# A change to a kernel

A Trainium2 kernel in raw Bass for eight cores. Each change is traced through the code before it is run; then its result is given, and at the end why.

## The inputs

From the reference program:

~~~python
kernel_name = 'mk_decoder_preln_d2_seqx_r8_5ab0f9'
~~~

The reference program's inputs, by name, type and shape, before any split over the cores:

~~~text
x: float32 [2, 256, 512]
ctx_4096: float32 [2, 512, 512]
L0_attn_Wq: float32 [512, 512]
L0_attn_bq: float32 [512]
L0_attn_Wk: float32 [256, 512]
L0_attn_bk: float32 [256]
L0_attn_Wv: float32 [256, 512]
L0_attn_bv: float32 [256]
L0_xattn_x1_scale: float32 [1]
L0_xattn_x1_zp: float32 [1]
L0_xattn_x2_scale: float32 [1]
L0_xattn_x2_zp: float32 [1]
L0_ffn_W: float32 [512, 512]
L0_ffn_b: float32 [512]
L1_attn_w_qkv: float32 [1536, 512]
L1_attn_b_qkv: float32 [1536]
L1_attn_w_out: float32 [512, 512]
L1_attn_b_out: float32 [512]
L1_xattn_Wq: float32 [512, 4096]
L1_xattn_Wk: float32 [512, 1024]
L1_xattn_Wv: float32 [512, 1024]
L1_xattn_Wo: float32 [4096, 512]
L1_xattn_q_norm_w: float32 [128]
L1_xattn_k_norm_w: float32 [128]
L1_ffn_base_W: float32 [512, 512]
L1_ffn_base_b: float32 [512]
L1_ffn_router_W: float32 [15, 512]
L1_ffn_router_b: float32 [15]
L1_ffn_A: float32 [8, 16, 512]
L1_ffn_B: float32 [8, 512, 16]
L1_ffn_expert_map: int32 [15]
~~~

## The kernel

This version passes the check below. Parts that the changes do not touch are left out, as marked.

~~~python
from contextlib import ExitStack
import numpy as np
import concourse.bass as bass
from concourse import mybir
F32 = mybir.dt.float32
BF16 = mybir.dt.bfloat16
I32 = mybir.dt.int32
ALU = mybir.AluOpType
ACT = mybir.ActivationFunctionType
AX = mybir.AxisListType
CORES = 8
P = 128
D = 512
# ... lines 14 to 20 left out
ROWS = SEQ // PER_BATCH
# ... lines 22 to 32 left out
KVH = 8
GQ = 4
# ... lines 35 to 40 left out
PIECE = 1024
PIECES = 10
STAGES = 4
KNS = 3
STEP = 256
EXT = 64
KHI, KLO, QLO, ALI, MAX, MSK = 0, HD, 2 * HD, 3 * HD, 3 * HD + 3, 3 * HD + 5
HALF = P // 2
VW = 32
def self_order(na, extras):
    order = []
    split_at = 0 if na > 1 else 1
    def parts(item):
        return [("part", item, c) for c in range(C)]
# ... lines 55 to 133 left out
A1_PADS = {("turn_q", 0): 2, ("max", 0, 0): 4, ("part", ("project", 2, 0), 0): 3, ("turn_q", 1): 1, ("max", 1, 0): 3}
# ... lines 135 to 148 left out
KVSEQ = [i for items in STRETCHES for i in items]
def decoder_program(nc, x, m0_scales, ctx_n, ctx_t, a0_w, a0_b, wkv, f0_w, f0_b, a1_w, a1_b, a1_wo, a1_bo,
                    x1_wq, x1_wo, x1_qn, x1_kn, f1_w, f1_b, f1_ar, f1_rb, f1_bt, f1_map, own, out):
# ... lines 152 to 154 left out
    def sem(name):
        return ctx.enter_context(nc.semaphore(name))
    with ctx:
# ... lines 158 to 173 left out
        lnrs = sb("lnrs", [P, T])
        lnve = sb("lnve", [P, T])
        neghalf = sb("neghalf", [P, 4])
        tabled = sb("tabled", [P, 1])
        fb = sb("fb", [P, D])
        boutb = sb("boutb", [P, D])
        colb = sb("colb", [P, D])
        HIGH = sb("HIGH", [P, PIECES * PIECE], BF16)
        LOW = sb("LOW", [P, PIECES * PIECE], BF16)
        CXTH, CXTL = (w[:, 0:2 * PIECE].rearrange("p (c n) -> p c n", c=C) for w in (HIGH, LOW))
        WH, WL = (w[:, 2 * PIECE:].rearrange("p (m c n) -> p m c n", m=2, c=C)[:, ::-1] for w in (HIGH, LOW))
        late = HIGH[:].bitcast(F32)
        F1T = late[:, 0:C * D].rearrange("p (c d) -> p c d", c=C)
        AR = late[:, C * D:C * D + C * (P + ROUTES)].rearrange("p (c d) -> p c d", c=C)
# ... lines 188 to 193 stand in the diff
                  for n in (0, 1))
        KTH, KTL = (kv[:, n * part:(n + 1) * part].bitcast(BF16).rearrange("p (h k) -> p h k", h=KVH) for n in (2, 3))
        W0 = kv[:, 0:2 * C * D].rearrange("p (s c m f) -> p s c m f", s=2, c=C, m=4)
        CXN = kv[:, 4096:4096 + CT * D]
        STG = kv[:, 6144:6144 + STAGES * PIECE].rearrange("p (s n) -> p s n", s=STAGES)
        FW = kv[:, 10240:10240 + C * D]
        room = sb("room", [P, ROOM])
        at = [0]
        def take(n):
            at[0] += n
            return room[:, at[0] - n:at[0]]
        W1 = take(G * C * 3 * P).rearrange("p (s c m f) -> p s c m f", s=G, c=C, m=3)
        WO = take(G * D).rearrange("p (g o) -> p g o", g=G)
        brow = take(G * 3 * P)
        nat_at = at[0]
        nat = take(2 * 4 * T * P)
        NAT = nat.rearrange("p (s m n) -> p s m n", s=2, m=4)
        KE = take(2 * T * HG * EXT // 2).bitcast(BF16).rearrange("p (s t e) -> p s t e", s=2, t=T)
        QE = take(2 * T * HG * EXT // 2).bitcast(BF16).rearrange("p (s t e) -> p s t e", s=2, t=T)
        KR = take(2 * 512).bitcast(BF16).rearrange("p (s n) -> p s n", s=2)
        QR = take(2 * 512).bitcast(BF16).rearrange("p (s n) -> p s n", s=2)
        VX = take(3 * T * HG * VW).rearrange("p (s a e) -> p s a e", s=3, e=VW)
        WID = 3 * P
        pe32 = take(RING * 2 * WID)
        PE32 = pe32.rearrange("p (r h k) -> p r h k", r=RING, h=2)
        quant = take(T * D)
        OTS = quant[:, 0:HG // 4 * T * P]
        SET = C * 3 * P
        W1P = [w.bitcast(BF16).rearrange("p (a n) -> p a n", a=2)
               for w in (take(SET), *(room[:, n * SET:(n + 1) * SET] for n in range(G - 1)))]
        att = take(G * T * P)
        ATT = att.rearrange("p (g n) -> p g n", g=G)
        CXQ = att.bitcast(BF16).rearrange("p (k d) -> p k d", k=CT)
        AT = take(T * P).rearrange("p (t f) -> p t f", t=T)
# ... lines 228 to 232 left out
        KN = nat[:, 0:KNS * D].rearrange("p (s d) -> p s d", s=KNS)
        SQJ = nat[:, KNS * D:KNS * D + 4 * P].rearrange("p (s d) -> p s d", s=4)
        used = at[0]
        at[0] = 0
        WQ = take(2 * C * D)
        WO1 = take(GQ * D)
        assert at[0] <= G * C * 3 * P
        at[0] = G * C * 3 * P
        wo_more = take(GQ * D)
        PX = take(2 * KEYS).rearrange("p (j k) -> p j k", j=2)
        assert at[0] <= nat_at
        at[0] = nat_at + 2 * 4 * T * P
        wq_more, wo_last = take(C * D), take(GQ * D)
        PXH, PXL = (take(2 * KEYS).bitcast(BF16).rearrange("p (s j k) -> p s j k", s=2, j=2) for _ in range(2))
# ... lines 247 to 259 stand in the diff
        posk = sb("posk", [P, T])
        albf = sb("albf", [P, 1, T * HG])
        albb = sb("albb", [P, 3, T * HG], BF16)
        qs = sb("qs", [P, 4])
        qsr = sb("qsr", [P, 2])
        qc = sb("qc", [P, 4])
        qa = sb("qa", [P, T])
        qb = sb("qb", [P, T])
        rowc = sb("rowc", [P, T])
        wab = sb("wab", [P, 1])
        wsc = sb("wsc", [P, 2])
        msq = sb("msq", [P, T])
        mab = sb("mab", [P, T])
        rrs = sb("rrs", [P, T])
        amx = sb("amx", [P, T])
# ... lines 275 to 292 left out
        HALVES = [(slice(i * ROWS, (i + 1) * ROWS), slice(i * D // 2, (i + 1) * D // 2)) for i in range(2)]
# ... lines 294 to 313 left out
        acc = ctx.enter_context(nc.psum_tensor("acc", [P, 1024], F32))
        OB = [acc[:, 0:512], acc[:, 512:1024]]
        RB = [TB[0][:], TB[1][:], OB[0], OB[1]]
# ... lines 317 to 328 left out
        m0_affine, m0_shift, m0_q, m0_turned, m0_xqt_a, m0_xqt_d, m0_rows, m0_prod, m0_y = (sem(f"m0_{n}") for n in (
            "affine", "shift", "quantised", "turned", "xqt_act", "xqt_dve", "rowsum", "product", "y"))
        f0_ms, f0_rms, f0_ready, f0_scaled, f0_q, f0_turned, f0_xqt_a, f0_xqt_d, f0_prod, f0_y, f0_gelu, f0_x = (
            sem(f"f0_{n}") for n in ("meansq", "rms", "scales", "scaled", "quantised", "turned", "xqt_act", "xqt_dve", "product", "y",
                                     "gelu", "added"))
        kv_proj, kv_nat, kv_ss, kv_eps, kv_r, kv_kn, kv_turned, kv_kth, kv_ktl, kv_vlow = (sem(f"kv_{n}") for n in (
            "proj", "natural", "squares", "plus_eps", "rms", "normed", "turned", "kt_high", "kt_low", "v_low"))
        cv_proj, cv_high, cv_low = (sem(f"ctx_v_{n}") for n in ("proj", "high", "low"))
        table_in = sem("table_loaded")
        xt_high, xt_low, own_mm, xts_ready, w1_high, w1_low = (sem(n) for n in (
            "xt_high", "xt_low", "own_rows", "xts_ready", "a1_w_high", "a1_w_low"))
        wq_in = [sem(f"wq_in{i}") for i in range(3)]
        wo_in = [sem(f"wo_in{i}") for i in range(3)]
        q_proj, q_nat, q_ss, q_eps, q_fac, q_turned, q_high, q_low = (sem(f"q_{n}") for n in (
            "proj", "natural", "squares", "plus_eps", "factor", "turned", "high", "low"))
# ... lines 344 to 349 stand in the diff
         g_out) = (sem(f"f1_{n}") for n in ("turned", "xt", "logits", "logits_max", "exps", "sel", "sel_turned",
                                            "selT", "w", "wexp", "h", "hT", "y", "oexp", "out"))
        class Steps:
            def __init__(self, eng, s):
                self.eng, self.s, self.n = eng, s, 0
            def __call__(self, ins):
                self.mark(ins)
                self.wait()
            def mark(self, ins):
                self.n += 1
                ins.then_inc(self.s, 1)
            def wait(self):
                self.eng.wait_ge(self.s, self.n)
        class Count:
            def __init__(self, s, base, n):
# ... lines 365 to 367 left out
        class SelfAttention:
            def __init__(self, n, na, extras, pads, before=None):
# ... lines 370 to 373 left out
                ends = {"b_in": 16, "proj": T * sets, "nat": T * sets, "high": 2 * sets + G, "low": sets + G,
                        "turned": sets + 2 * G, "out_act": G, "out_dve": sets + G, "scores": 7 * G, "max": 3 * G,
                        "msplit": G, "exps": 4 * G, "pv": 2 * G, "gathered": G, "o_turned": G, "o": G, "done": G,
# ... lines 377 to 381 left out
                (self.proj, self.nat, self.high, self.low, self.turned, self.out_act, self.out_dve, self.scores,
                 self.max, self.msplit, self.exps, self.pv, self.gathered, self.o_turned, self.o, self.done, self.att_turned,
                 self.att, self.y, self.b_in) = (self.counts[w] for w in (
                     "proj", "nat", "high", "low", "turned", "out_act", "out_dve", "scores", "max", "msplit",
                     "exps", "pv", "gathered", "o_turned", "o", "done", "att_turned", "att", "y", "b_in"))
                kinds = ("turn_k", "turn_q", "turn_m", "turn_o", "turn_att", "colsum", "weight_sum")
                filled = [i[1] if i[0] == "part" else i for i in self.order
                          if i[0] in kinds or (i[0] == "part" and i[2] == 0)]
                self.in_acc = {}
                for i, item in enumerate(self.order):
                    if item[0] == "part" and item[2] == 0:
                        at_ = [o for o in self.order[:i] if o[0] == "exp"][-1:]
                        if at_ and at_[0][2] == 2:
                            self.in_acc[item[1]] = at_[0][1]
# ... lines 396 to 398 left out
                self.highs = [i for i in self.order for _ in range(2 if i[0] == "keys" else 1)
# ... lines 400 to 404 left out
            def home(self, item):
                if item in self.in_acc:
                    return OB[(self.in_acc[item] + 1) % 2]
                return TB[self.bank(item)][:]
            def filled_ahead(self, g):
                return [i for i, at_ in self.in_acc.items() if at_ == g - 1]
# ... lines 411 to 420 left out
            def emptied(self, item):
# ... lines 422 to 429 left out
                if item[0] == "key":
                    return kv_nat, PROJ.index(("proj_k", item[1])) + 1
# ... lines 432 to 438 left out
        PROJ = [i for i in KVSEQ if i[0].startswith("proj")]
        at_inside = len([i for items in STRETCHES[:4] for i in items if i in PROJ])
        PROJ[at_inside:at_inside] = [("proj_k", n) for n in KEYS_INSIDE]
        PROJ_V = [i for i in PROJ if i[0] == "proj_v"]
# ... lines 443 to 446 left out
        def triangles(blocks, mask, n):
            for i in range(2):
                part = slice(i * HALF, (i + 1) * HALF)
                mm = nc.tensor.matmul(blocks[part, :, part], identb[part, part],
                                      mask[part, part].unsqueeze(1).to_broadcast([HALF, n, HALF]), start=False, stop=True)
            return mm
        def self_pe(pe, s):
            na = s.na
            def acc_free(item):
# ... lines 456 to 458 left out
                elif s is a1:
                    pe.wait_ge(*kv_emptied(kv_last(3, 4)))
            def ring_free(item):
# ... lines 462 to 464 left out
                elif s is a1:
# ... lines 466 to 474 left out
            spare = OB[1] if s is a0 else S[3]
            for item in s.order:
                kind = item[0]
                if s is a1 and item == ("max", 0, 1):
                    spare = OB[1]
# ... lines 480 to 482 left out
                if kind == "part":
                    _, filled, c = item
# ... lines 485 to 487 left out
                    if filled[0] == "project":
                        _, st, t = filled
                        nw = na + 2
                        if s is a0:
# ... lines 492 to 508 left out
                    if c == C - 1:
                        mm.then_inc({"project": s.proj.sem, "value": cv_proj, "key": kv_proj}[filled[0]], 1)
# ... lines 511 to 526 left out
                elif kind == "max":
                    _, g, r = item
# ... lines 529 to 537 left out
                    for i in range(n):
                        o = (i + (0 if r == 0 else 2 * (r - 1))) * 2 * P
                        for kt in range(w // P):
                            for half, bank in enumerate(banks):
                                rows = slice(half * EXT, (half + 1) * EXT)
# ... lines 543 to 549 left out
                elif kind == "exp":
                    _, g, r = item
# ... lines 552 to 558 left out
                    for n, (kt, qt) in enumerate(((0, 0), (0, 1), (1, 1))):
                        for hh, bank in enumerate(banks):
                            rows = slice(hh * EXT, (hh + 1) * EXT)
# ... lines 562 to 566 left out
                elif kind == "pv":
                    _, g, half = item
# ... lines 569 to 575 left out
                    if s is a1 and half == 0 and g < 2:
# ... lines 577 to 579 left out
                    for kt in range(T):
                        for j in range(4):
                            r, hh = 2 * half + j // 2, j % 2
                            o = kt * 2 * P
                            mm = nc.tensor.matmul(OB[g % 2][j * VW:(j + 1) * VW, cols + kt * P:cols + T * P],
# ... lines 585 to 588 left out
                elif kind == "turn_o":
# ... lines 590 to 597 left out
                    spare = OB[g % 2]
# ... lines 599 to 605 left out
                elif kind == "out":
                    _, g, t = item
# ... lines 608 to 625 left out
        def split_high(act, n):
            act.wait_ge(piece_in[n % STAGES], 16 * (n // STAGES + 1))
            nc.scalar.copy(HIGH[:, n * PIECE:(n + 1) * PIECE], STG[:, n % STAGES, :]).then_inc(piece_high, 1)
        def split_low(pool, n):
            pool.wait_ge(piece_high, n + 1)
            for o in range(0, PIECE, STEP):
                at_ = slice(n * PIECE + o, n * PIECE + o + STEP)
                sub = nc.gpsimd.tensor_tensor(LOW[:, at_], STG[:, n % STAGES, o:o + STEP], HIGH[:, at_], ALU.subtract)
            sub.then_inc(piece_low, 1)
        def load_table(function):
            nc.scalar.activation(tabled[:], neghalf[:, 0:1], function).then_inc(table_in, 1)
        def weights_high(act, n):
# ... lines 638 to 640 left out
            nc.scalar.copy(W1P[n][:, 0], W1[:, n].rearrange("p c m f -> p (c m f)")).then_inc(w1_high, 1)
        def weights_low(pool, n):
            pool.wait_ge(w1_high, n + 1)
            w = W1[:, n].rearrange("p c m f -> p (c m f)")
            for o in range(0, C * 3 * P, STEP):
                sub = nc.gpsimd.tensor_tensor(W1P[n][:, 1, o:o + STEP], w[:, o:o + STEP], W1P[n][:, 0, o:o + STEP],
                                              ALU.subtract)
            sub.then_inc(w1_low, 1)
        def self_act(act, s, scale):
            na = s.na
            for item in s.order:
                kind = item[0]
                if kind == "keys":
# ... lines 654 to 657 left out
                    nc.scalar.copy(rows_of(KE[:, st % 2], 0, 2),
# ... lines 659 to 662 left out
                    nc.scalar.copy(VX[:, st % 3, :, 0:HD], heads(NAT[:, st % 2, 1])).then_inc(s.high.sem, 1)
# ... lines 664 to 670 left out
                elif kind == "turn_q":
                    n = item[1]
                    act.wait_ge(*s.turned(s.turned_at(item)))
                    nc.scalar.copy(QR[:, n % 2, :], TBb[s.bank(item)]).then_inc(s.out_act.sem, 1)
                elif kind == "exp":
                    _, g, r = item
# ... lines 677 to 682 left out
                elif kind == "gather":
# ... lines 684 to 687 left out
                    nc.scalar.copy(OTS[:], OB[g % 2]).then_inc(s.gathered.sem, 1)
                elif kind == "turn_att":
                    g = item[1]
                    act.wait_ge(*s.att_turned(g + 1))
                    nc.scalar.copy(ATT[:, g, :], TB[s.bank(item)][:, 0:T * P]).then_inc(s.att.sem, 1)
# ... lines 693 to 708 left out
        def self_pool(pool, s):
            na = s.na
            for item in s.order:
# ... lines 712 to 717 left out
                elif item == ("quantise_ctx", 0):
                    pool.wait_ge(ctx_in, 16)
                    pool.wait_ge(qs_ready, 1)
                    for o in range(0, CT * D, 2 * STEP):
                        quantised = nc.gpsimd.tensor_scalar(CXN[:, o:o + 2 * STEP], CXN[:, o:o + 2 * STEP], qsr[:, 1:2],
                                                            qs[:, 3:4], ALU.mult, ALU.add)
                    quantised.then_inc(ctx_q, 1)
                elif item == ("quantise_w", 2):
# ... lines 726 to 728 left out
                    for o in range(0, C * D, 2 * STEP):
                        shifted = nc.gpsimd.tensor_scalar(quantised[:, o:o + 2 * STEP], FW[:, o:o + 2 * STEP], 1.0, -ROUND,
                                                          ALU.mult, ALU.add)
                    shifted.then_inc(w_q, 1)
                elif item == ("quantise_w", 0):
                    pool.wait_ge(small_evac, s.smalls.index(("weight_sum",)) + 1)
                    for o in range(0, C * D, 2 * STEP):
                        rounded = nc.gpsimd.tensor_scalar(FW[:, o:o + 2 * STEP], FW[:, o:o + 2 * STEP], wsc[:, 1:2], ROUND,
                                                          ALU.mult, ALU.add)
                    rounded.then_inc(w_q, 1)
        def self_dve(dve, s, scale, steps):
            na, nw = s.na, s.na + 2
            for item in s.order:
                kind = item[0]
                if kind == "project":
                    _, st, t = item
# ... lines 745 to 754 left out
                elif kind == "low_k":
                    st = item[1]
                    if s is a1:
# ... lines 758 to 761 left out
                    if s is a1:
                        steps.wait()
                    nc.vector.tensor_tensor(rows_of(KE[:, st % 2], KLO)[:, :, 0], heads(NAT[:, st % 2, 0]),
                                            rows_of(KE[:, st % 2], KHI)[:, :, 0], ALU.subtract).then_inc(s.low.sem, 1)
                elif kind == "low_q":
# ... lines 767 to 770 left out
                    nc.vector.scalar_tensor_tensor(out=rows_of(qe, QLO)[:, :, 0],
                                                   in0=heads(NAT[:, (g // na) % 2, s.queries_of(g)]), scalar=scale,
                                                   in1=rows_of(qe, 0)[:, :, 0], op0=ALU.mult, op1=ALU.subtract
# ... lines 774 to 779 left out
                elif kind == "max":
                    _, g, r = item
# ... lines 782 to 788 left out
                    if r == 2:
# ... lines 790 to 793 left out
                        nc.vector.tensor_tensor(rows[:, :, :, MAX + 1], nmax[:, g % 2], rows[:, :, :, MAX],
                                                ALU.subtract).then_inc(s.msplit.sem, 1)
                elif kind == "turn_o":
# ... lines 797 to 800 left out
                    if s is a1 and g > 0:
                        dve.wait_ge(*s.att_turned(g))
                    dst = AT if s is a1 else osc[:]
# ... lines 804 to 806 left out
                    if s is a0:
                        dve.wait_ge(*s.o(g + 1))
                        f0 = (g % na) * 2 * P + (g // na) * P
                        nc.vector.tensor_tensor(X[:, :, f0:f0 + P], X[:, :, f0:f0 + P], osc[:], ALU.add
                                                ).then_inc(s.done.sem, 1)
# ... lines 812 to 816 left out
                elif item == ("quantise_ctx", 2):
                    dve.wait_ge(ctx_q, 2)
                    nc.vector.tensor_scalar(CXQ[:].rearrange("p k d -> p (k d)"), CXN, ROUND + 255.0, ROUND + 128.0,
                                            ALU.min, ALU.subtract).then_inc(ctx_q, 1)
# ... lines 821 to 846 left out
        def project_chunk(bank, m, kt, half, c):
# ... lines 848 to 851 left out
            f = slice(half * 512, (half + 1) * 512)
# ... lines 853 to 857 left out
        def value_high(bank, kt, half):
            return nc.scalar.copy(VH[:, kt, half * 4:half * 4 + 4, :].rearrange("p h d -> p (h d)"), bank)
        def value_low(bank, kt, half):
            v = slice(half * 4, half * 4 + 4)
            return nc.vector.tensor_tensor(VL[:, kt, v, :].rearrange("p h d -> p (h d)"), bank,
                                           VH[:, kt, v, :].rearrange("p h d -> p (h d)"), ALU.subtract)
# ... lines 864 to 866 left out
        def kv_emptied(item):
            kind, n = item
            if kind == "proj_k":
                return kv_nat, PROJ.index(item) + 1
# ... lines 871 to 873 left out
        def kv_pe(pe, items):
            for item in items:
                kind, n = item
                at_ = KVSEQ.index(item)
                if at_ >= 4:
                    pe.wait_ge(*kv_emptied(KVSEQ[at_ - 4]))
# ... lines 880 to 885 left out
                else:
                    m, units = (0, KUNITS) if kind == "proj_k" else (1, VUNITS)
                    project_kv(kv_bank(item), m, *units[n]).then_inc(kv_proj, 1)
        def key_copy(act, item, bank=None):
            n = item[1]
            act.wait_ge(kv_proj, PROJ.index(item) + 1)
            if n >= KNS:
                act.wait_ge(kv_turned, n - KNS + 1)
            nc.scalar.copy(KN[:, n % KNS, :], bank if bank is not None else kv_bank(item)).then_inc(kv_nat, 1)
        def key_squares(act, n):
            act.wait_ge(kv_nat, PROJ.index(("proj_k", n)) + 1)
# ... lines 897 to 901 left out
        def kv_act(act, items):
            for item in items:
# ... lines 904 to 910 left out
                else:
# ... lines 912 to 914 left out
                    else:
                        act.wait_ge(kv_proj, PROJ.index(item) + 1)
                        value_high(kv_bank(item), *VUNITS[n]).then_inc(kv_nat, 1)
        def kv_dve(dve, items):
            for item in items:
                kind, n = item
                if kind == "turn_k":
                    kt, half = KUNITS[n]
                    h, k = slice(half * 4, half * 4 + 4), slice(kt * P, (kt + 1) * P)
                    dve.wait_ge(kv_kth, n + 1)
                    nc.vector.scalar_tensor_tensor(out=KTL[:, h, k], in0=kv_bank(item).rearrange("p (h k) -> p h k", h=4),
                                                   scalar=wqk[:, 0:1], in1=KTH[:, h, k], op0=ALU.mult, op1=ALU.subtract
                                                   ).then_inc(kv_ktl, 1)
                elif kind == "proj_v":
                    dve.wait_ge(kv_nat, PROJ.index(item) + 1)
# ... lines 930 to 941 left out
        def block_stats(dve, s, g):
            dve.wait_ge(*s.done(g + 1))
# ... lines 944 to 966 left out
        def ln_normalise():
            for t in range(T):
                nc.vector.tensor_scalar(XN[:, t, :], X[:, t, :], lnmv[:, t, 0:1], lnrs[:, t:t + 1], ALU.subtract,
# ... lines 970 to 980 left out
        def turned_parts_high(act, n):
            for t in range(T):
                act.wait_ge(ln_turned, T * TURNS[n] + t + 1)
                nc.scalar.copy(XTH[:, :, t * P:(t + 1) * P], turned(t)).then_inc(xt_high, 1)
        def turned_parts_low(dve, n):
            for t in range(T):
                dve.wait_ge(xt_high, T * (TURNS[n] - 1) + t + 1)
                nc.vector.tensor_tensor(XTL[:, :, t * P:(t + 1) * P], turned(t), XTH[:, :, t * P:(t + 1) * P], ALU.subtract
# ... lines 989 to 993 left out
            return (XRING.index(item) + 1) % 2
        def q_bank(h):
            return S[h] if h < 2 else TB[x_bank(("q", h))]
        def qt_bank(h):
            return S[2 + h] if h < 2 else TB[x_bank(("qt", h))]
        def kv_last(bank, stretches=len(STRETCHES)):
            return [i for items in STRETCHES[:stretches] for i in items if KVSEQ.index(i) % 4 == bank][-1]
        def pt_emptied(h, i):
            return (x_ptd, h + 1) if i in PT_DVE else (x_pta, 2 * h + PT_ACT.index(i) + 1)
        def x_emptied(item):
            if item[0] == "q":
                return q_nat, item[1] + 1
            if item[0] == "qt":
                return q_low, item[1] + 1
# ... lines 1008 to 1013 stand in the diff
            def piece(n):
                if n >= STAGES:
                    sp.wait_ge(piece_low, n - STAGES + 1)
                src = ctx_t[n] if n < 2 else wkv[n - 2]
                sp.dma_start(STG[:, n % STAGES, :], src).then_inc(piece_in[n % STAGES], 16)
            def late_loads():
                sp.wait_ge(kv_proj, len(PROJ))
                for dst, src in ((F1T, f1_w), (AR, f1_ar), (BT, f1_bt),
                                 *((f1bb[half], f1_b[cols].partition_broadcast(ROWS)) for half, cols in HALVES)):
                    sp.dma_start(dst, src).then_inc(late_in, 16)
            for t in range(T):
                sp.dma_start(X[:, t, :], x[:, t, :]).then_inc(x_in[t], 16)
            sp.dma_start(W0[:, 0, 0:C // 2], a0_w[0, :, 0:C // 2]).then_inc(a0.w_in[0], 16)
            sp.dma_start(W0[:, 0, C // 2:], a0_w[0, :, C // 2:]).then_inc(a0.w_rest, 16)
# ... lines 1028 to 1055 left out
            sp.dma_start(mapi[:], f1_map).then_inc(f1_small_in, 16)
            sp.wait_ge(*a1.proj(G * T))
            for h in range(2):
                sp.dma_start(WQs[h], x1_wq[h]).then_inc(wq_in[h], 16)
            sp.dma_start(WOs[0], x1_wo[0]).then_inc(wo_in[0], 16)
            sp.wait_ge(*a1.y(T))
            sp.dma_start(WOs[1], x1_wo[1]).then_inc(wo_in[1], 16)
            sp.dma_start(WQs[2], x1_wq[2]).then_inc(wq_in[2], 16)
            sp.dma_start(WOs[2], x1_wo[2]).then_inc(wo_in[2], 16)
            for h in range(3, 5):
                sp.wait_ge(q_proj, h - 2)
                sp.dma_start(WQs[h % 3], x1_wq[h]).then_inc(wq_in[h % 3], 16)
            for h in range(5, KVH + 3):
                if h < KVH:
                    sp.wait_ge(q_proj, h - 2)
# ... lines 1071 to 1079 stand in the diff
            sp.wait_ge(out_done, 32)
        @block.gpsimd
        def _(pool):
            nc.gpsimd.memset(onesb[:], 1.0).then_inc(warm, 1)
            nc.gpsimd.memset(ident[:], 0.0).then_inc(zeroed, 1)
            nc.gpsimd.memset(neghalf[:], -0.5).then_inc(half_set, 1)
            pool.wait_ge(zeroed, 1)
            nc.gpsimd.affine_select(out=ident[:], in_=ident[:], compare_op=ALU.not_equal, fill=1.0, base=0,
                                    pattern=[[-1, P]], channel_multiplier=1).then_inc(consts, 1)
            nc.gpsimd.memset(GEL[:, 0, 0:2 * P], 0.0).then_inc(zeroed, 1)
            pool.wait_ge(half_set, 1)
            ln_pool(pool, 0)
            pool.wait_ge(consts, 1)
            nc.gpsimd.tensor_copy(identb[:], ident[:]).then_inc(identb_done, 1)
            pool.wait_ge(zeroed, 2)
# ... lines 1095 to 1113 left out
            pool.wait_ge(ln_norm, T * NORMS[2] + T)
            for t in range(T):
                for cols in (slice(o, o + STEP) for o in range(0, D, STEP)):
                    add = nc.gpsimd.tensor_tensor(X[:, t, cols], X[:, t, cols], XN[:, t, cols], ALU.add)
            add.then_inc(rows_set, 1)
            kv_pool(pool, STRETCHES[1][2:])
            ln_pool(pool, 3)
            kv_pool(pool, STRETCHES[2])
            weights_low(pool, 1)
            pool.wait_ge(ln_norm, T * NORMS[3] + T)
            pool.wait_ge(bout_in, 32)
            for t in range(T):
                for cols in (slice(o, o + STEP) for o in range(0, D, STEP)):
                    add = nc.gpsimd.tensor_tensor(X[:, t, cols], X[:, t, cols], boutb[:, cols], ALU.add)
            add.then_inc(rows_set, 1)
# ... lines 1129 to 1139 stand in the diff
        def warm_up(n, bank=OB[0]):
            for _ in range(n):
                nc.tensor.matmul(bank.rearrange("p (n k) -> p n k", k=P), onesb[:],
                                 onesb[:].unsqueeze(1).to_broadcast([P, 512 // P, P]), start=True, stop=True)
        @block.tensor
        def _(pe):
            pe.wait_ge(warm, 1)
            warm_up(12)
            pe.wait_ge(consts, 1)
            ln_pe(pe, 0)
            warm_up(3)
            pe.wait_ge(identb_done, 3)
            pe.wait_ge(consts, 6)
            pe.wait_ge(xt_act, T)
            self_pe(pe, a0)
            warm_up(4, OB[1])
# ... lines 1156 to 1158 left out
            pe.wait_ge(*a0.done(G))
# ... lines 1160 to 1247 left out
                qh, ql = QTH[:, h % 2, j * P:(j + 1) * P], QTL[:, h % 2, j * P:(j + 1) * P]
                for k0, k1 in ((0, 512), (512, KEYS)):
                    mm = split_product(pair[j][:, k0:k1], qh, ql, KTH[:, h, k0:k1], KTL[:, h, k0:k1], True, True)
                mm.then_inc(x_sc, 1)
            def turn_probs(h, i):
                b = ring_free(("pt", h, i))
                if i == 0:
                    pe.wait_ge(x_lo, 2 * h + 2)
                for kk in range(2):
                    for a, src in enumerate((PXH, PXL)):
                        for j in range(2):
                            o = ((kk * 2 + a) * 2 + j) * P
                            mm = nc.tensor.transpose(TBb[b][:, o:o + P], src[:, h % 2, j, (2 * i + kk) * P:(2 * i + kk + 1) * P],
                                                     identb[:])
# ... lines 1262 to 1268 stand in the diff
                    pe.wait_ge(*kv_emptied(kv_last(2)))
                if h == 4 and i == 0:
                    pe.wait_ge(kv_vlow, len(PROJ_V))
                pe.wait_ge(*pt_emptied(h, i))
                for kk in range(2):
                    k, slot = 2 * i + kk, (3 * h + i) % 6
                    mm = split_product(OB[0][:, 0:2 * P], VH[:, k, h, :], VL[:, k, h, :], PXT[:, slot, kk, 0, :],
                                       PXT[:, slot, kk, 1, :], k == 0, k == KT_N - 1)
                if i == 2:
                    mm.then_inc(x_pv, 1)
# ... lines 1279 to 1292 stand in the diff
                for i, (_, cols) in enumerate(HALVES):
                    nc.tensor.matmul(own_sum(i), OWN[:, t, :], X[:, t, cols], start=(t == 0), stop=False)
            kv_pe(pe, STRETCHES[5][:2])
            for h in range(2):
                project_q(h)
            kv_pe(pe, STRETCHES[5][2:5])
            for h in range(2):
                turn_q(h)
            kv_pe(pe, STRETCHES[5][5:])
            for j in range(2):
                scores(0, j)
            kv_pe(pe, STRETCHES[6][:2])
            for j in range(2):
                scores(1, j)
            kv_pe(pe, STRETCHES[6][2:])
# ... lines 1308 to 1315 left out
                turn_probs(h, 0)
                if h + 2 < KVH:
                    project_q(h + 2)
                turn_probs(h, 1)
                if h >= 1:
                    project_out(h - 1)
                if h + 2 < KVH:
                    turn_q(h + 2)
                probs_v(h, 0)
                turn_probs(h, 2)
                probs_v(h, 1)
                if h == KVH - 1:
                    residual(1)
            probs_v(KVH - 1, 2)
            project_out(KVH - 1)
# ... lines 1331 to 1337 stand in the diff
                return mm
            for t in range(T):
                by_halves(OWN[:, t, :], X[:, t, :], start=(t == 0))
            by_halves(fold[:], YS)
            warm_up(4, TB[1][:])
            pe.wait_ge(late_in, 80)
            for c in range(C):
                if c % 2 == 0:
                    pe.wait_ge(ln_norm, T * 4 + c // 2 + 1)
                mm = nc.tensor.transpose(S[1][:, c * ROWS:(c + 1) * ROWS], XN1[:, c * P:(c + 1) * P],
                                         ident[0:ROWS, 0:ROWS])
            mm.then_inc(g_turned, 1)
            warm_up(2, TB[1][:])
            pe.wait_ge(g_xt, 1)
            for c in range(C):
# ... lines 1353 to 1370 left out
        def _(act):
            for t in range(T):
                act.wait_ge(ln_turned, t + 1)
                nc.scalar.copy(XT[:, :, t * P:(t + 1) * P], turned(t)).then_inc(xt_act, 1)
# ... lines 1375 to 1382 left out
            nc.scalar.copy(XQT[:, 0:2, :].rearrange("p c n -> p (c n)"), Sb[2][:, 0:512]).then_inc(m0_xqt_a, 1)
# ... lines 1384 to 1392 left out
            nc.scalar.copy(XQT[:, 0:2, :].rearrange("p c n -> p (c n)"), Sb[2][:, 0:512]).then_inc(f0_xqt_a, 1)
# ... lines 1394 to 1407 left out
            nc.scalar.copy(XTS[:].rearrange("p c n -> p (c n)"), S[3][:, 0:C * ROWS]).then_inc(xts_ready, 1)
            def natural(h):
# ... lines 1410 to 1413 left out
                nc.scalar.copy(QN[:, h % 2, :], q_bank(h)[:, 0:2 * XD]).then_inc(q_nat, 1)
            def turned_high(h):
# ... lines 1416 to 1418 left out
                nc.scalar.copy(QTH[:, h % 2, :], qt_bank(h)[:, 0:2 * P]).then_inc(q_high, 1)
# ... lines 1420 to 1424 left out
                                     scale=cq[:, h, j:j + 1], accum_out=xsum[:, h, j:j + 1]).then_inc(x_exp, 1)
            def probs_high(h, j):
                act.wait_ge(x_ri, 2 * h + j + 1)
                if h >= 2:
                    act.wait_ge(x_pt, 3 * (h - 2) + 3)
                nc.scalar.activation(PXH[:, h % 2, j, :], PX[:, j, :], ACT.Copy, scale=xri[:, h, j:j + 1]
                                     ).then_inc(x_hi, 1)
            def probs_turned(h, i):
                act.wait_ge(x_pt, 3 * h + i + 1)
                if h >= 2:
                    act.wait_ge(x_pv, h - 1)
                nc.scalar.copy(PXT[:, (3 * h + i) % 6].rearrange("p k a n -> p (k a n)"), TBb[x_bank(("pt", h, i))]
                               ).then_inc(x_pta, 1)
            def heads_out(h):
# ... lines 1439 to 1445 stand in the diff
            kv_act(act, STRETCHES[5][2:5])
            for h in range(2):
                turned_high(h)
            kv_act(act, STRETCHES[5][5:])
            for j in range(2):
                exps(0, j)
            for j in range(2):
                probs_high(0, j)
            kv_act(act, STRETCHES[6][:2])
            for j in range(2):
# ... lines 1456 to 1461 stand in the diff
                    heads_out(h - 1)
                probs_turned(h, 0)
                if 2 <= h + 1 < KVH:
                    exps(h + 1, 1)
                if h + 2 < KVH:
                    natural(h + 2)
                if h + 1 < KVH:
                    probs_high(h + 1, 0)
                if h + 2 < KVH:
                    turned_high(h + 2)
                if h + 1 < KVH:
                    probs_high(h + 1, 1)
                probs_turned(h, 2)
            heads_out(KVH - 1)
            act.wait_ge(x_y, KVH)
            for _, cols in HALVES:
                nc.scalar.copy(YS[:, cols], OB[1][:, cols]).then_inc(y_evac, 1)
            act.wait_ge(g_turned, 1)
            nc.scalar.copy(XT1[:].rearrange("p c n -> p (c n)"), S[1][:, 0:C * ROWS]).then_inc(g_xt, 1)
# ... lines 1481 to 1484 left out
            nc.scalar.copy(selT, TB[0][0:ROUTES, 0:ROWS]).then_inc(g_selT, 1)
# ... lines 1486 to 1488 left out
        def _(dve):
# ... lines 1490 to 1517 left out
            for a in range(3):
                steps(nc.vector.tensor_copy(albb[:, a, :], albf[:, 0, :]))
                steps(nc.vector.tensor_tensor(albf[:, 0, :], albf[:, 0, :], albb[:, a, :], ALU.subtract))
# ... lines 1521 to 1531 left out
            nc.vector.tensor_scalar(XQ[:, 0, :], TMP[:, 0, :], ROUND + 255.0, ROUND + 128.0, ALU.min, ALU.subtract
                                    ).then_inc(m0_q, 1)
            steps(nc.vector.tensor_scalar(TMP[:, 1, :], TMP[:, 1, :], 0.0, ROUND, ALU.max, ALU.add))
            nc.vector.tensor_scalar(XQ[:, 1, :], TMP[:, 1, :], ROUND + 255.0, ROUND + 128.0, ALU.min, ALU.subtract
# ... lines 1536 to 1570 left out
            nc.vector.tensor_scalar(XQ[:, 0, :], TMP[:, 0, :], ROUND, None, ALU.subtract).then_inc(f0_q, 1)
            dve.wait_ge(f0_scaled, 1)
            steps(nc.vector.tensor_scalar(TMP[:, 1, :], TMP[:, 1, :], -128.0, ROUND, ALU.max, ALU.add))
            nc.vector.tensor_scalar(XQ[:, 1, :], TMP[:, 1, :], ROUND + 127.0, ROUND, ALU.min, ALU.subtract).then_inc(f0_q, 1)
# ... lines 1575 to 1615 left out
            def turned_low(h):
                dve.wait_ge(q_high, h + 1)
                nc.vector.tensor_tensor(QTL[:, h % 2, :], qt_bank(h)[:, 0:2 * P], QTH[:, h % 2, :], ALU.subtract
                                        ).then_inc(q_low, 1)
            def row_max(h, j):
                dve.wait_ge(x_sc, 2 * h + j + 1)
                steps(nc.vector.tensor_reduce(xmx[:, h, j:j + 1], pair[j][:, 0:KEYS], AX.X, ALU.max))
                dve.wait_ge(q_fac, h + 1)
                nc.vector.tensor_scalar(xnb[:, h, j:j + 1], xmx[:, h, j:j + 1], cq[:, h, j:j + 1], -1.0, ALU.mult,
                                        ALU.mult).then_inc(x_nb, 1)
            def invert_sum(h, j):
                dve.wait_ge(x_exp, 2 * h + j + 1)
                nc.vector.reciprocal(xri[:, h, j:j + 1], xsum[:, h, j:j + 1]).then_inc(x_ri, 1)
            def probs_low(h, j):
                dve.wait_ge(x_hi, 2 * h + j + 1)
# ... lines 1631 to 1645 stand in the diff
            for h in range(2):
                q_factors(h)
            kv_dve(dve, STRETCHES[5][2:5])
            for h in range(2):
                turned_low(h)
            kv_dve(dve, STRETCHES[5][5:])
            softmax(0)
            for j in range(2):
# ... lines 1654 to 1671 stand in the diff
            dve.wait_ge(g_oexp, 1)
            nc.vector.tensor_scalar(oexp, expi[:].rearrange("i e r -> i (e r)"), mapf[:, 0:1], None, ALU.is_equal
                                    ).then_inc(g_oexp, 1)
            for i in range(2):
                dve.wait_ge(y_fold, i + 1)
                steps.mark(nc.vector.bn_stats(lnst[0:ROWS, i, :], own_sum(i)))
            steps.wait()
            steps(nc.vector.bn_aggr(lnmv[0:ROWS, 0, :], lnst[0:ROWS].rearrange("p t s -> p (t s)")))
            nc.vector.tensor_scalar(lnve[0:ROWS, 0:1], lnmv[0:ROWS, 0, 1:2], LN_EPS, None, ALU.add).then_inc(ln_var, 1)
            dve.wait_ge(ln_rstd, 6)
            for i, (_, cols) in enumerate(HALVES):
                nc.vector.tensor_scalar(XN1[:, cols], own_sum(i), lnmv[0:ROWS, 0, 0:1], lnrs[0:ROWS, 0:1],
                                        ALU.subtract, ALU.mult).then_inc(ln_norm, 1)
            dve.wait_ge(g_lg, 1)
            nc.vector.tensor_tensor(lg[:, 0:ROUTES], S[2][0:ROWS, 0:ROUTES], rbb[:], ALU.add).then_inc(g_lgd, 1)
# ... lines 1687 to 1700 left out
            nc.vector.tensor_tensor(OUT, OB[0][:, 0:D // 2], f1bb, ALU.add).then_inc(g_out, 1)
def laid_out(inputs):
# ... lines 1703 to 1709 left out
    half = [slice(i * P, (i + 1) * P) for i in range(4)]
# ... lines 1711 to 1716 left out
    shared = {
# ... lines 1718 to 1722 left out
        "x1_wq": a["L1_xattn_Wq"].reshape(C, P, KVH, GQ * XD).transpose(2, 1, 0, 3),
        "x1_wo": a["L1_xattn_Wo"].reshape(KVH, GQ, XD, D).transpose(0, 2, 1, 3),
# ... lines 1725 to 1744 left out
ORDER = ("x", "m0_scales", "ctx_n", "ctx_t", "a0_w", "a0_b", "wkv", "f0_w", "f0_b", "a1_w", "a1_b", "a1_wo", "a1_bo",
         "x1_wq", "x1_wo", "x1_qn", "x1_kn", "f1_w", "f1_b", "f1_ar", "f1_rb", "f1_bt", "f1_map", "own")
# ... lines 1747 to 1758 left out
~~~

## The check

Each version is built for the chip and then run in the instruction-level simulator with its race detector on. The run must end, and the outputs must be finite and agree with the reference within bounds. A version can fail by a data race, a semaphore race, a deadlock, NaN or inf, wrong values, a read of memory that it has not written, or a refusal by the build. The simulator fills memory that was never written with NaN and refuses most reads of bytes that still belong to an earlier tile.

## Change 1, to the kernel above

~~~diff
--- before.py
+++ after.py
@@ -188,6 +188,8 @@
         late_low = LOW[:].bitcast(F32)
         BT = late_low[:, 0:D]
         f1bb = late_low[:, D:D + D // 2]
+        woh, wol = (LOW[:, 3 * D + n * 2 * GQ * D:3 * D + (n + 1) * 2 * GQ * D].rearrange("p (s f) -> p s f", s=2)
+                    for n in (0, 1))
         kv = sb("kv", [P, 4 * KVH * KEYS // 2])
         part = KVH * KEYS // 2
         VH, VL = (kv[:, n * part:(n + 1) * part].bitcast(BF16).rearrange("p (k h d) -> p k h d", k=KT_N, h=KVH)
@@ -247,13 +249,13 @@
         PXT = take(6 * 512).bitcast(BF16).rearrange("p (s k a n) -> p s k a n", s=6, k=2, a=2)
         QN = take(2 * 2 * P).rearrange("p (s n) -> p s n", s=2)
         QTH, QTL = (take(2 * P).bitcast(BF16).rearrange("p (s n) -> p s n", s=2) for _ in range(2))
-        OT = take(2 * 2 * P).rearrange("p (s n) -> p s n", s=2)
+        OTH, OTL = (take(2 * P).bitcast(BF16).rearrange("p (s n) -> p s n", s=2) for _ in range(2))
         XTS = take(C * ROWS).rearrange("p (c n) -> p c n", c=C)
         assert max(at[0], used) <= ROOM, (at[0], used)
         WQs = [WQ[:, 0:C * D], WQ[:, C * D:2 * C * D], wq_more]
         WOs = [WO1, wo_more, wo_last]
         WQs = [w.rearrange("p (c f) -> p c f", c=C) for w in WQs]
-        WOs = [w.rearrange("p (h f) -> p h f", h=GQ) for w in WOs]
+        WOH, WOL = (w.rearrange("p s (h f) -> p s h f", h=GQ) for w in (woh, wol))
         nmax = sb("nmax", [P, 2, 2, HG])
         rinv = sb("rinv", [P, T * HG])
         osc = sb("osc", [P, T, P])
@@ -344,6 +346,7 @@
         x_sc, x_nb, x_exp, x_ri, x_hi, x_lo, x_pt, x_pta, x_ptd, x_pv, x_ot, x_y = (sem(f"x1_{n}") for n in (
             "scores", "neg_max", "exps", "sum_inv", "probs_high", "probs_low", "probs_turned", "pt_act", "pt_dve",
             "pv", "ot", "y"))
+        wo_high_act, wo_high_dve, wo_low, x_otl = (sem(f"x1_{n}") for n in ("wo_high_act", "wo_high_dve", "wo_low", "ot_low"))
         y_evac, y_fold = sem("y_evac"), sem("y_fold")
         late_in, f1_small_in = sem("f1_in"), sem("f1_small_in")
         (g_turned, g_xt, g_lg, g_lgd, g_exp, g_sel, g_selturned, g_selT, g_w, g_wexp, g_h, g_hT, g_y, g_oexp,
@@ -1008,6 +1011,12 @@
             return pt_emptied(*item[1:])
         def own_sum(half):
             return S[2 * half][0:ROWS, HALVES[half][1]]
+        WO_ACT, WO_DVE = slice(0, GQ * D // 2), slice(GQ * D // 2, GQ * D)
+        def out_weights_free(eng, h):
+            eng.wait_ge(wo_in[h % 3], 16 * (h // 3 + 1))
+            eng.wait_ge(kv_proj, len(PROJ))
+            if h >= 2:
+                eng.wait_ge(x_y, h - 1)
         block = ctx.enter_context(nc.Block())
         @block.sync
         def _(sp):
@@ -1071,9 +1080,9 @@
                     sp.dma_start(WQs[h % 3], x1_wq[h]).then_inc(wq_in[h % 3], 16)
                 elif h == KVH:
                     late_loads()
-                if h - 3 >= 3:
-                    sp.wait_ge(x_y, h - 5)
-                    sp.dma_start(WOs[(h - 3) % 3], x1_wo[h - 3]).then_inc(wo_in[(h - 3) % 3], 16)
+                if 3 <= h - 2 < KVH:
+                    sp.wait_ge(wo_low, h - 4)
+                    sp.dma_start(WOs[(h - 2) % 3], x1_wo[h - 2]).then_inc(wo_in[(h - 2) % 3], 16)
             sp.wait_ge(g_out, 1)
             for half, cols in HALVES:
                 sp.dma_start(out[:, cols], OUT[half]).then_inc(out_done, 16)
@@ -1129,11 +1138,22 @@
             self_pool(pool, a1)
             ln_pool(pool, 4)
             kv_pool(pool, STRETCHES[4] + STRETCHES[5])
+            def out_weights_low(h):
+                for done, part in ((wo_high_dve, WO_DVE), (wo_high_act, WO_ACT)):
+                    pool.wait_ge(done, h + 1)
+                    for o in range(part.start, part.stop, STEP):
+                        at_ = slice(o, o + STEP)
+                        sub = nc.gpsimd.tensor_tensor(wol[:, h % 2, at_], WOs[h % 3][:, at_], woh[:, h % 2, at_], ALU.subtract)
+                sub.then_inc(wo_low, 1)
             for h in range(KVH):
                 if h == 2:
                     kv_pool(pool, STRETCHES[6])
+                if h >= 2:
+                    out_weights_low(h - 2)
                 pool.wait_ge(q_eps, h + 1)
                 nc.gpsimd.tensor_tensor(cq[:, h, :], ssq[:, h, :], neghalf[:, 0:2], ALU.pow).then_inc(q_fac, 1)
+            for h in range(KVH - 2, KVH):
+                out_weights_low(h)
             pool.wait_ge(ln_var, 6)
             nc.gpsimd.tensor_tensor(lnrs[0:ROWS, 0:1], lnve[0:ROWS, 0:1], neghalf[0:ROWS, 0:1], ALU.pow
                                     ).then_inc(ln_rstd, 1)
@@ -1262,7 +1282,7 @@
                 mm.then_inc(x_pt, 1)
             def probs_v(h, i):
                 if i == 0 and h > 0:
-                    pe.wait_ge(x_ot, h)
+                    pe.wait_ge(x_otl, h)
                 if h == 0 and i == 0:
                     pe.wait_ge(cv_low, len(VALUES))
                     pe.wait_ge(kv_vlow, PROJ_V.index(("proj_v", 9)) + 1)
@@ -1279,14 +1299,16 @@
             def project_out(h):
                 if h == 0:
                     pe.wait_ge(*kv_emptied(kv_last(3)))
-                pe.wait_ge(x_ot, h + 1)
-                pe.wait_ge(wo_in[h % 3], 16 * (h // 3 + 1))
+                pe.wait_ge(x_otl, h + 1)
+                pe.wait_ge(wo_low, h + 1)
+                products = ((OTH, WOH), (OTL, WOH), (OTH, WOL))
                 for j in range(2):
-                    for half in range(2):
-                        o = j * P + half * ROWS
-                        mm = nc.tensor.matmul(OB[1][half * ROWS:(half + 1) * ROWS, :], OT[:, h % 2, o:o + ROWS],
-                                              WOs[h % 3][:, 2 * half + j, :], start=(h == 0 and j == 0),
-                                              stop=(h == KVH - 1 and j == 1))
+                    for n, (o_half, w_half) in enumerate(products):
+                        for half in range(2):
+                            o = j * P + half * ROWS
+                            mm = nc.tensor.matmul(OB[1][half * ROWS:(half + 1) * ROWS, :], o_half[:, h % 2, o:o + ROWS],
+                                                  w_half[:, h % 2, 2 * half + j, :], start=(h == 0 and j == 0 and n == 0),
+                                                  stop=(h == KVH - 1 and j == 1 and n == 2))
                 mm.then_inc(x_y, 1)
             def residual(t):
                 pe.wait_ge(x_exp, 2 * KVH)
@@ -1331,7 +1353,7 @@
             for i, (_, cols) in enumerate(HALVES):
                 pe.wait_ge(y_evac, i + 1)
                 nc.tensor.matmul(own_sum(i), fold[:], YS[:, cols], start=False, stop=True).then_inc(y_fold, 1)
-            pe.wait_ge(x_ot, KVH)
+            pe.wait_ge(x_otl, KVH)
             def by_halves(lhsT, rhs, start=False, stop=False):
                 for half, cols in HALVES:
                     mm = nc.tensor.matmul(OB[0][half, 0:D // 2], lhsT, rhs[:, cols], start=start, stop=stop)
@@ -1439,7 +1461,10 @@
                 act.wait_ge(x_pv, h + 1)
                 if h >= 2:
                     act.wait_ge(x_y, h - 1)
-                nc.scalar.copy(OT[:, h % 2, :], OB[0][:, 0:2 * P]).then_inc(x_ot, 1)
+                nc.scalar.copy(OTH[:, h % 2, :], OB[0][:, 0:2 * P]).then_inc(x_ot, 1)
+            def out_weights_high(h):
+                out_weights_free(act, h)
+                nc.scalar.copy(woh[:, h % 2, WO_ACT], WOs[h % 3][:, WO_ACT]).then_inc(wo_high_act, 1)
             kv_act(act, STRETCHES[5][:2])
             for h in range(2):
                 natural(h)
@@ -1456,6 +1481,7 @@
                 exps(1, j)
             kv_act(act, STRETCHES[6][2:])
             for h in range(KVH):
+                out_weights_high(h)
                 if 2 <= h + 1 < KVH:
                     exps(h + 1, 0)
                 if h >= 1:
@@ -1631,15 +1657,24 @@
                 dve.wait_ge(x_ri, 2 * h + j + 1)
                 nc.vector.scalar_tensor_tensor(out=PXL[:, h % 2, j, :], in0=PX[:, j, :], scalar=xri[:, h, j:j + 1],
                                                in1=PXH[:, h % 2, j, :], op0=ALU.mult, op1=ALU.subtract).then_inc(x_lo, 1)
+            def heads_out_low(h):
+                dve.wait_ge(x_ot, h + 1)
+                nc.vector.tensor_tensor(OTL[:, h % 2, :], OB[0][:, 0:2 * P], OTH[:, h % 2, :], ALU.subtract
+                                        ).then_inc(x_otl, 1)
             def probs_turned(h, i):
                 dve.wait_ge(x_pt, 3 * h + i + 1)
                 if h >= 2:
                     dve.wait_ge(x_pv, h - 1)
                 nc.vector.tensor_copy(PXT[:, (3 * h + i) % 6].rearrange("p k a n -> p (k a n)").bitcast(F32),
                                       TB[x_bank(("pt", h, i))][:]).then_inc(x_ptd, 1)
-            def softmax(h):
+            def out_weights_high(h):
+                out_weights_free(dve, h)
+                nc.vector.tensor_copy(woh[:, h % 2, WO_DVE], WOs[h % 3][:, WO_DVE]).then_inc(wo_high_dve, 1)
+            def softmax(h, out=None):
                 for j in range(2):
                     row_max(h, j)
+                if out is not None and out >= 0:
+                    heads_out_low(out)
                 for j in range(2):
                     invert_sum(h, j)
             kv_dve(dve, STRETCHES[5][:2])
@@ -1654,18 +1689,24 @@
                 probs_low(0, j)
             softmax(1)
             kv_dve(dve, STRETCHES[6])
+            out_weights_high(0)
             for h in range(KVH):
                 if 2 <= h + 1 < KVH:
-                    softmax(h + 1)
+                    softmax(h + 1, h - 1)
+                elif h >= 1:
+                    heads_out_low(h - 1)
                 if h + 2 < KVH:
                     q_factors(h + 2)
                 probs_turned(h, 1)
+                if h + 1 < KVH:
+                    out_weights_high(h + 1)
                 if h + 1 < KVH:
                     probs_low(h + 1, 0)
                 if h + 2 < KVH:
                     turned_low(h + 2)
                 if h + 1 < KVH:
                     probs_low(h + 1, 1)
+            heads_out_low(KVH - 1)
             dve.wait_ge(f1_small_in, 32)
             dve.wait_ge(consts, 6)
             nc.vector.tensor_copy(mapf[:], mapi[:]).then_inc(g_oexp, 1)
~~~

### Trace

1. Hunks in order.
 - `woh, wol`: views of `LOW` starting at bf16 column 3*D.
 - `OT` becomes bf16 `OTH, OTL`. `WOs` stays flat, and `WOH, WOL` are 4-D views.
 - New semaphores: `wo_high_act`, `wo_high_dve`, `wo_low`, `x_otl`.
 - `out_weights_free` is added.
 - SP reloads `WOs` on `wo_low` instead of `x_y`, for index h-2.
 - Pool gains `out_weights_low`.
 - PE: `probs_v`, `project_out` and the final wait use `x_otl`; `project_out` runs three bf16 products.
 - ACT: `heads_out` writes `OTH`, and `out_weights_high` copies columns 0:1024.
 - DVE: `heads_out_low`, `out_weights_high` for columns 1024:2048, and a changed `softmax`.

2. Space. `LOW` has 10*1024 = 10240 bf16 columns. `BT` takes 0:1024 and `f1bb` takes 1024:1536. `woh` is 1536:5632 and `wol` is 5632:9728, each 2 slots of 2048. All fit and none overlaps the late loads. `OTH` and `OTL` take 256 fp32 words each, 512 in total, as `OT` did. Each is 512 bf16 = 2 slots of 256.

3. Is `LOW` still being read when `woh` is written? `CXTL` is 0:2048 and `WL` is 2048:10240, both read by PE projections. ACT and DVE pass `eng.wait_ge(kv_proj, len(PROJ))`, the last projection. Context value products come earlier on PE, and the Trainium skill's TensorE page states that matmuls start and complete in program order. Pool writes `wol` only after both high semaphores, so it inherits this. Closed for the printed views; left-out lines could alias `LOW` further.

4. Slot reuse of `woh`/`wol`. For h=2, slot 0 needs `x_y >= 1`, which is `project_out(0)` complete. That product had waited `wo_low >= 1`, so Pool's reads of `woh` slot 0 had ended too. For h=7, `x_y >= 6` is `project_out(5)`, slot 1. Pool's `wol` write for h follows highs that already met this wait. Ordered.

5. Reload of `WOs`. SP h runs 5..10 and the condition admits h=5..9, i.e. indices 3..7. Index 3: `wo_low >= 1`, slot 0 last held index 0. Index 5 (h=7): `wo_low >= 3`, slot 2 held index 2. Index 7 (h=9): `wo_low >= 5`, slot 1 held index 4. `wo_low` follows both high copies and Pool's own reads. The `.then_inc` sits on the last subtract. Each Q7 core works through its share in order and completion requires all eight, so earlier chunks are covered. Readers await `16 * (h // 3 + 1)`: index 7 needs 48 on slot 1, after loads 1, 4 and 7. Loads on a slot never overlap, because `wo_low` requires the previous one consumed.

6. `OTH`/`OTL` and PSUM. ACT `heads_out(h)` reads OB[0] after `x_pv >= h+1`. DVE reads it after `x_ot >= h+1`. PE writes it again in `probs_v(h+1, 0)` after `x_otl >= h+1`. No two engines meet in that bank. Overwriting `OTH` slot h%2 waits `x_y >= h-1`, whose product had waited `x_otl >= h-1`, so the DVE read of the old slot is also over. `OTL` inherits this through `x_ot`. The final OB[0] products wait `x_otl, KVH`.

7. Does every head get its low part once? DVE h=0: neither branch. h=1: `softmax(2, 0)` does head 0. h=6: `softmax(7, 5)`. h=7: the `elif` does head 6. After the loop: head 7. Count 8, in order. High copies on DVE: 0 before the loop, then 1..7. ACT does 0..7. Pool does 0..5 at h=2..7, then 6 and 7.

8. Deadlock, first trips. PE h=1 `project_out(0)` needs `x_otl >= 1` and `wo_low >= 1`. Pool gives the latter at its h=2, after `STRETCHES[6]`. It needs ACT's first loop line and DVE's `out_weights_high(0)`, both before PE h=1 is required. DVE stands at `heads_out_low(0)` inside `softmax(2, 0)`. It needs ACT `exps(2, 0)` and then `heads_out(0)`. `exps(2, 0)` needs `x_nb`, given by the earlier `row_max`, which needs `q_fac >= 3`. Pool gives that after `out_weights_low(0)`, which does not wait on it. `heads_out(0)` needs `x_pv >= 1`, meaning `probs_v(0, 2)`. Its printed place for head 7 is after the loop; for earlier heads it lies in left-out lines before `turn_probs(h, 0)`, and its inputs come from h=0. No cycle shows.

9. Middle trip h=4. DVE `out_weights_high(5)` waits `x_y >= 4`, i.e. `project_out(3)` in PE h=4. PE reaches it after `turn_probs(4, 1)`, whose result DVE has already awaited. It needs `x_otl >= 4` (done in DVE's `softmax(5, 3)`) and `wo_low >= 4`, which is Pool's `out_weights_low(3)` at its h=5. That needs ACT high 3 (ACT h=3) and DVE high 3 (DVE h=2), and Pool's preceding `q_fac` for head 4 needs `q_eps >= 5`, from DVE h=2. Closed. Index 5's load needs `wo_low >= 3` and `q_proj >= 5`, i.e. `project_q(4)` in PE h=2.
 ACT `out_weights_high(4)` waits `x_y >= 3`, `project_out(2)` in PE h=3. ACT had already waited for `turn_probs(3, 2)`, issued after it.

10. Last trip. `project_out(7)` needs `wo_low >= 8`: highs 7 come at ACT h=7 and at DVE h=6 after `x_y >= 6`. `x_otl >= 8` needs `heads_out(7)`, which needs `x_pv >= 8` from `probs_v(7, 2)`, issued earlier on PE. Nothing hangs. Pool then passes to `ln_var`, which DVE raises after PE's later folding.

11. Product values. `start` is true for h=0, j=0, n=0 on each 64-partition half. The halves are disjoint quadrants, so neither clears the other. The remaining five terms per half accumulate. `stop` falls on the last. high*high + low*high + high*low drops only low*low, about 2^-16 relative. Indices `2 * half + j` match the old ones.

12. Legality. Each matmul now has both operands bf16, with a [P,64] stationary and a 512-wide moving operand. The DVE subtract has one PSUM input. Pool touches only SBUF. Output dtype bf16 goes to SBUF. Four extra semaphores: the total cannot be formed.

13. DMA shapes. `sp.dma_start(WOs[0], x1_wo[0])` now has a flat [P, 2048] destination. The host transpose gives [128, 4, 512] unless left-out lines flatten it. Both sides are contiguous per partition, with equal element counts and the same order, so the values land correctly. Whether the builder demands identical ranks is not shown by the printed lines, and the Trainium skill does not say. This stays a residual risk rather than a finding.

14. Weighing. No race, cycle or wrong index was found. The riskiest new access is the write of `woh` over the old projection weights in `LOW`, closed by `eng.wait_ge(kv_proj, len(PROJ))` with reuse closed by `eng.wait_ge(x_y, h - 1)`. The forecast is a pass, with a build refusal over the flat DMA destination as the main alternative.

Verdict before the run: it passes the check (chance of passing: 77 in 100).

### Result

The version passed the check. It also gave the right result on a Trainium2 chip.

## Why change 1 passed

A near version deadlocked:

~~~text
DeadlockException: Deadlock detected!
simulate(): machine quiescent with 36 timeline(s) still parked — deadlock:
  core 0 I-112: parked on SemWait { wait: SyncWait { sync_type: semaphore, id: 184, ant_name: Some("q_proj"), wait_mode: sem_ge_imm, wait_value: Some(5), wait_reg: None }, receive_overhead_ns: 0 }
  core 0 I-2530: parked on SemWait { wait: SyncWait { sync_type: semaphore, id: 199, ant_name: Some("x1_pt_act"), wait_mode: sem_ge_imm, wait_value: Some(3), wait_reg: None }, receive_overhead_ns: 29 }
[cut]
~~~

From that version to this one (the hunks that bear on the fault; 4 others are left out):

~~~diff
--- before.py
+++ after.py
@@ -1481,8 +1481,6 @@
                 exps(1, j)
             kv_act(act, STRETCHES[6][2:])
-            out_weights_high(0)
             for h in range(KVH):
-                if h + 1 < KVH:
-                    out_weights_high(h + 1)
+                out_weights_high(h)
                 if 2 <= h + 1 < KVH:
                     exps(h + 1, 0)
~~~

The change could most easily have broken at the in-order position of a slot-reuse wait. In `out_weights_free`, head 2 waits `x_y >= 1`, which is `project_out(0)`. PE reaches that only after `turn_probs(1, 1)`, and it also needs `x_otl >= 1`.

The near version had ACT call `out_weights_high(h + 1)` first in the loop. At h=1 it therefore waited for `x_y >= 1` ahead of `heads_out(0)` and `probs_turned(1, 0)`. PE is parked on `x1_pt_act` at 3, which `pt_emptied(1, 0)` gives. Likely this is the ring wait of `turn_probs(1, 1)`, ahead of `project_out(0)`. ACT then waits for PE and PE for ACT. Independently, `project_out(0)` could never get `x_otl >= 1`, because `heads_out(0)` stood behind the same ACT wait. SP on `q_proj` at 5 fits: `project_q(3)` was done, and `project_q(4)` belongs to PE's h=2. The ACT wait itself is cut from the message.

This version calls `out_weights_high(h)` there. Head 2's wait comes at ACT h=2, after `heads_out(0)`, `probs_turned(1, 0)` and `probs_turned(1, 2)`. The rule comes from the code: one engine's stream meets its waits in program order.

The trace in hindsight. The forecast was right. Steps 8 to 10 decided it, by tracing PE, ACT, DVE and Pool against each other. Step 8 tested `heads_out(0)` but not ACT's head 2 wait, the first with an `x_y` condition. Step 9 tested the same relation at head 4, where it holds.

Step 11 is false in "The remaining five terms per half accumulate": five remain within head 0, but the group runs over 8 heads with 2 × 3 terms each, so 48 terms and 47 after the start.

Step 3 is false in "Pool writes `wol` only after both high semaphores": `out_weights_low` waits for `wo_high_dve`, writes the `WO_DVE` columns, and only then waits for `wo_high_act`. The conclusion stands, because either copy has already passed the `kv_proj` wait in `out_weights_free`.

The result settles step 13's doubt about the flat destination, step 12's semaphore count, and step 3's possible alias in left-out lines as far as the run can show. Step 8 left the place of `probs_v(0, 2)` to unseen lines.

To carry over. When a double-buffered copy is added to an in-order engine stream, take the first head whose reuse wait bites and check that everything the awaited product needs from that same engine, directly or through another engine's ring wait, is issued before it.
